# A change to a kernel

A Trainium2 kernel in raw Bass. Each change is traced through the code before it is run; then its result is given, and at the end why.

## The inputs

From the reference program:

~~~python
kernel_name = 'mk_adj_resnorm_d2_adj_r2_97ec63'
~~~

The reference program's inputs, by name, type and shape:

~~~text
x: float32 [4096, 512]
adj: float32 [4096, 4096]
L0_gnn_key: float32 [4096, 512]
L0_gnn_value: float32 [4096, 512]
L0_gnn_Wq: float32 [512, 512]
L0_gnn_bq: float32 [512]
L0_gnn_Wk: float32 [512, 512]
L0_gnn_bk: float32 [512]
L0_gnn_Wv: float32 [512, 512]
L0_gnn_bv: float32 [512]
L0_gnn_Wm: float32 [512, 512]
L0_gnn_bm: float32 [512]
L1_gnn_W: float32 [512, 512]
L1_gnn_b: float32 [512]
~~~

## The kernel

This version passes the check below. Parts that the changes do not touch are left out, as marked.

~~~python
import concourse.bass as bass
from concourse import mybir
from contextlib import ExitStack
fp32 = mybir.dt.float32
f32r = mybir.dt.float32r
fp16 = mybir.dt.float16
bf16 = mybir.dt.bfloat16
ALU = mybir.AluOpType
ACT = mybir.ActivationFunctionType
AX = mybir.AxisListType
HI, LO = 0, 1
PASSES = ((HI, HI), (LO, HI), (HI, LO))
def wait(eng, sem, value):
    if not isinstance(value, int) or value > 0:
        eng.wait_ge(sem, value)
def attention_then_aggregation(nc, x, adj, key, value, wq, bq, wk, bk, wv, bv, wm, bm, w1, b1, out):
    N, D = x.shape
    P = 128
    KD = D // P
    NT = N // P
    HALF = N // 2
    MT = HALF // P
    C = 512
    MC = HALF // C
    TC = C // P
    SCALE = 1.0 / float(N) ** 0.5
    EPS_SCORE = 1e-5
    MASKED = -1e9
    EPS_LN = 1e-5
    ctx = ExitStack()
    def sb(scope, name, shape, dt):
        return scope.enter_context(nc.sbuf_tensor(name, shape, dt))
    def sem(name):
        return ctx.enter_context(nc.semaphore(name))
    t_dram = nc.dram_tensor("t_dram", [NT, P, 2 * D], fp32).ap()
    kt_dram = nc.dram_tensor("kt_dram", [P, 2, KD, HALF], fp32).ap()
    vp_dram = nc.dram_tensor("vp_dram", [P, 2, MT, D], fp32).ap()
    o_dram = nc.dram_tensor("o_dram", [N, D], fp32).ap()
    adj_bf = nc.dram_tensor("adj_bf", [N, N], bf16).ap()
    z_dram = nc.dram_tensor("z_dram", [N, D], fp32).ap()
    with ctx:
        ps = ctx.enter_context(nc.psum_tensor("ps", [P, 8, C], fp32))
        ident = sb(ctx, "ident", [P, P], fp32)
        c_all = sb(ctx, "c_all", [P, NT], fp32)
# ... lines 45 to 49 left out
        KT = sb(resident, "KT", [P, 2, KD, HALF], f32r)
        VP = sb(resident, "VP", [P, 2, MT, D], f32r)
        prep = resident.enter_context(ExitStack())
        Aq = sb(prep, "Aq", [P, 2, KD, D], f32r)
        Wvm = sb(prep, "Wvm", [P, 2, KD, D], f32r)
        bq_k = sb(prep, "bq_k", [P, D], fp32)
        bk_q = sb(prep, "bk_q", [P, D], fp32)
        bqbk = sb(prep, "bqbk", [P, 1], fp32)
        raw = ExitStack()
        wa = sb(raw, "wa", [P, KD, D], fp32)
        wb = sb(raw, "wb", [P, KD, D], fp32)
        wc = sb(raw, "wc", [P, KD, D], fp32)
        wd = sb(raw, "wd", [P, KD, D], fp32)
        bcol = sb(raw, "bcol", [P, 3, KD], fp32)
        brep = sb(raw, "brep", [P, 3, KD, P], fp32)
# ... lines 65 to 70 left out
        s_rmm, s_rout = sem("bias_rows_made"), sem("bias_rows_out")
# ... lines 72 to 74 left out
        with nc.Block() as block:
            @block.gpsimd
            def _(pool):
                nc.gpsimd.memset(ident[:, :], 0.0).then_inc(s_ident, 1)
                nc.gpsimd.memset(ones[:, :], 1.0).then_inc(s_one, 1)
                pool.wait_ge(s_ident, 1)
                nc.gpsimd.affine_select(out=ident[:, :], in_=ident[:, :], compare_op=ALU.not_equal, fill=1.0,
                                        base=0, pattern=[[-1, P]], channel_multiplier=1).then_inc(s_ident, 1)
            @block.sync
            def _(sp):
                for e in range(KD):
                    sp.dma_start(wa[:, e, :], wq[e * P:(e + 1) * P, :]).then_inc(s_w[e], 16)
                    sp.dma_start(wb[:, e, :], wk[e * P:(e + 1) * P, :]).then_inc(s_w[e], 16)
                with nc.allow_non_contiguous_dma(reason="three bias vectors, once"):
                    for n, b in enumerate((bq, bk, bv)):
                        sp.dma_start(bcol[:, n, :], b.rearrange("(k p) -> p k", p=P)).then_inc(s_bc, 16)
                sp.dma_start(bias_o[:, :], bm.rearrange("(a n) -> a n", a=1).to_broadcast([P, D])).then_inc(s_bm, 16)
                sp.dma_start(wc[:, :, :], wv.rearrange("(e p) d -> p e d", p=P)).then_inc(s_wv, 16)
                sp.dma_start(wd[:, :, :], wm.rearrange("(o p) e -> p o e", p=P)).then_inc(s_wm, 16)
            @block.tensor
            def _(pe):
                for e in range(KD):
                    pe.wait_ge(s_w[e], 32)
                    for d in range(KD):
                        last = nc.tensor.matmul(ps[:, d, :], wa[:, e, d * P:(d + 1) * P], wb[:, e, :],
                                                start=(e == 0), stop=(e == KD - 1))
                        if e == KD - 1:
                            last.then_inc(s_amm, 1)
                pe.wait_ge(s_rep, 3)
                for bank, b, w in ((4, 0, wb), (5, 1, wa)):
                    for e in range(KD):
                        last = nc.tensor.matmul(ps[:, bank, :], brep[:, b, e, :], w[:, e, :],
                                                start=(e == 0), stop=(e == KD - 1))
                    last.then_inc(s_rmm, 1)
                for e in range(KD):
                    last = nc.tensor.matmul(ps[:, 6, 0:1], brep[:, 0, e, :], bcol[:, 1, e:e + 1],
                                            start=(e == 0), stop=(e == KD - 1))
                last.then_inc(s_rmm, 1)
                pe.wait_ge(s_wm, 16)
                pe.wait_ge(s_wv, 16)
                pe.wait_ge(s_ident, 2)
                pe.wait_ge(s_alo, KD)
                for e in range(KD):
                    for o in range(KD):
                        last = nc.tensor.transpose(ps[:, e, o * P:(o + 1) * P], wd[:, o, e * P:(e + 1) * P], ident[:, :])
                    last.then_inc(s_wmt, 1)
                pe.wait_ge(s_wmc, KD)
                pe.wait_ge(s_rout, 3)
                for d in range(KD):
                    for e in range(KD):
                        last = nc.tensor.matmul(ps[:, 4 + d, :], wc[:, e, d * P:(d + 1) * P], wb[:, e, :],
                                                start=(e == 0), stop=(e == KD - 1))
                    last.then_inc(s_vmm, 1)
                for e in range(KD):
                    last = nc.tensor.matmul(ps[:, 0, :], brep[:, 2, e, :], wb[:, e, :],
                                            start=(e == 0), stop=(e == KD - 1))
                last.then_inc(s_bmm, 1)
            @block.scalar
            def _(act):
                act.wait_ge(s_bc, 48)
                act.wait_ge(s_one, 1)
                for b in range(3):
                    for e in range(KD):
                        last = nc.scalar.activation(brep[:, b, e, :], ones[:, :], ACT.Copy, scale=bcol[:, b, e:e + 1])
                    last.then_inc(s_rep, 1)
                for d in range(KD):
                    act.wait_ge(s_amm, d + 1)
                    nc.scalar.activation(Aq[:, HI, d, :], ps[:, d, :], ACT.Copy, scale=SCALE).then_inc(s_ahi, 1)
                act.wait_ge(s_rmm, 3)
                for e in range(KD):
                    act.wait_ge(s_wmt, e + 1)
                    nc.scalar.activation(wb[:, e, :], ps[:, e, :], ACT.Copy).then_inc(s_wmc, 1)
                for d in range(KD):
                    act.wait_ge(s_vmm, d + 1)
                    nc.scalar.activation(Wvm[:, HI, d, :], ps[:, 4 + d, :], ACT.Copy).then_inc(s_vhi, 1)
            @block.vector
            def _(dve):
                for d in range(KD):
                    dve.wait_ge(s_ahi, d + 1)
                    nc.vector.scalar_tensor_tensor(out=Aq[:, LO, d, :], in0=ps[:, d, :], scalar=SCALE,
                                                   in1=Aq[:, HI, d, :].bitcast(fp32), op0=ALU.mult,
                                                   op1=ALU.subtract).then_inc(s_alo, 1)
                dve.wait_ge(s_rmm, 3)
                nc.vector.tensor_scalar(bq_k[:, :], ps[:, 4, :], SCALE, None, ALU.mult).then_inc(s_rout, 1)
                nc.vector.tensor_scalar(bk_q[:, :], ps[:, 5, :], SCALE, None, ALU.mult).then_inc(s_rout, 1)
                nc.vector.tensor_scalar(bqbk[:, :], ps[:, 6, 0:1], SCALE, None, ALU.mult).then_inc(s_rout, 1)
                for d in range(KD):
                    dve.wait_ge(s_vhi, d + 1)
                    nc.vector.tensor_tensor(Wvm[:, LO, d, :], ps[:, 4 + d, :], Wvm[:, HI, d, :].bitcast(fp32),
                                            ALU.subtract).then_inc(s_vlo, 1)
                dve.wait_ge(s_bmm, 1)
                dve.wait_ge(s_bm, 16)
                nc.vector.tensor_tensor(bias_o[:, :], ps[:, 0, :], bias_o[:, :], ALU.add).then_inc(s_bout, 1)
        raw.close()
        work = ExitStack()
        rows_a = sb(work, "rows_a", [P, 2, D], fp32)
        rows_b = sb(work, "rows_b", [P, 2, D], fp32)
        srcT = sb(work, "srcT", [P, 2, 2, D], f32r)
        t_full = sb(work, "t_full", [P, 2, D], fp32)
        t_split = sb(work, "t_split", [P, 2, 2 * D], f32r)
        c_tmp = sb(work, "c_tmp", [P, 2], fp32)
        xu = sb(work, "xu", [P, D], fp32)
        a_in = [sem("a_in%d" % b) for b in range(2)]
        b_in = [sem("b_in%d" % b) for b in range(2)]
        k_tr, k_hi, k_lo = sem("k_tr"), sem("k_hi"), sem("k_lo")
        v_tr, vt_hi, vt_lo = sem("v_tr"), sem("vt_hi"), sem("vt_lo")
        v_mm, vp_hi, vp_lo = sem("v_mm"), sem("vp_hi"), sem("vp_lo")
        kt_st, vp_st = sem("kt_st"), sem("vp_st")
        x_tr, xt_hi, xt_lo = sem("x_tr"), sem("xt_hi"), sem("xt_lo")
        c_sum, c_out = sem("c_sum"), sem("c_out")
        t_mm, t_add, t_tr, t_hi, t_lo = [sem(n) for n in ("t_mm", "t_add", "t_tr", "t_hi", "t_lo")]
        t_st = [sem("t_st%d" % b) for b in range(2)]
        BA, BB, BC = 0, 2, 4
        def transposes(bank, source, slot):
            for k in range(KD):
                last = nc.tensor.transpose(ps[:, bank, k * P:(k + 1) * P], source[:, slot, k * P:(k + 1) * P], ident[:, :])
            return last
        def project(bank, slot, w):
            n = 0
            for s, m in PASSES:
                for k in range(KD):
                    last = nc.tensor.matmul(ps[:, bank, :], srcT[:, slot, s, k * P:(k + 1) * P], w[:, m, k, :],
                                            start=(n == 0), stop=(n == 3 * KD - 1))
                    n += 1
            return last
        with nc.Block() as block:
            @block.sync
            def _(sp):
                def kv_loads(i, section):
                    half = (1 - section) * HALF
                    for b in range(2):
                        g = section * MT + 2 * i + b
                        wait(sp, k_tr, g - 1)
                        sp.dma_start(rows_a[:, b, :], key[bass.ds(half + (2 * i + b) * P, P), :]).then_inc(a_in[b], 16)
                        wait(sp, v_tr, g - 1)
                        sp.dma_start(rows_b[:, b, :], value[bass.ds(half + (2 * i + b) * P, P), :]).then_inc(b_in[b], 16)
                def x_loads(i):
                    for b in range(2):
                        g = 2 * i + b
                        wait(sp, x_tr, g - 1)
                        wait(sp, c_sum, g - 1)
                        sp.dma_start(rows_a[:, b, :], x[bass.ds(g * P, P), :]).then_inc(a_in[b], 16)
                kv_loads(0, 0)
                with sp.Fori(1, MT // 2) as i:
                    kv_loads(i, 0)
                sp.wait_ge(k_tr, MT)
                x_loads(0)
                sp.wait_ge(vp_lo, MT)
                with sp.Fori(1, NT // 2) as i:
                    sp.dma_start(vp_dram[:, :, bass.ds(i - 1, 1), :],
                                 VP[:, :, bass.ds(i - 1, 1), :].bitcast(fp32)).then_inc(vp_st, 16)
                    x_loads(i)
                sp.dma_start(vp_dram[:, :, MT - 1, :], VP[:, :, MT - 1, :].bitcast(fp32)).then_inc(vp_st, 16)
                sp.wait_ge(x_tr, NT)
                sp.wait_ge(c_sum, NT)
                kv_loads(0, 1)
                with sp.Fori(1, MT // 2) as i:
                    kv_loads(i, 1)
            @block.tensor
            def _(pe):
                def kv_project(g, b):
                    pe.wait_ge(vt_lo, g + 1)
                    wait(pe, vp_lo, g - 1)
                    project(BC + b, b, Wvm).then_inc(v_mm, 1)
                def kv_step(i, section, first):
                    for b in range(2):
                        g = section * MT + 2 * i + b
                        pe.wait_ge(a_in[b], 16 * (section * (MT // 2 + NT // 2) + i + 1))
                        wait(pe, k_lo, g - 1)
                        transposes(BA + b, rows_a, b).then_inc(k_tr, 1)
                        pe.wait_ge(b_in[b], 16 * (section * MT // 2 + i + 1))
                        wait(pe, vt_lo, g - 1)
                        transposes(BB + b, rows_b, b).then_inc(v_tr, 1)
                        if not (first and b == 0):
                            kv_project(g - 1, 1 - b)
                def kv(section):
                    for i in range(2):
                        kv_step(i, section, i == 0)
                    with pe.Fori(2, MT // 2) as i:
                        kv_step(i, section, False)
                    kv_project((section + 1) * MT - 1, 1)
                def x_step(g, b, i):
                    if i is not None:
                        pe.wait_ge(a_in[b], 16 * (MT // 2 + i + 1))
                        wait(pe, xt_lo, g - 1)
                        transposes(BA + b, rows_a, b).then_inc(x_tr, 1)
                    if not isinstance(g, int) or 1 <= g <= NT:
                        pe.wait_ge(xt_lo, g)
                        wait(pe, t_add, g - 2)
                        project(BC + 1 - b, 1 - b, Aq).then_inc(t_mm, 1)
                    if not isinstance(g, int) or g >= 2:
                        pe.wait_ge(t_add, g - 1)
                        wait(pe, t_lo, g - 3)
                        transposes(BB + b, t_full, b).then_inc(t_tr, 1)
                pe.wait_ge(s_ident, 2)
                kv(0)
                pe.wait_ge(k_lo, MT)
                pe.wait_ge(vp_lo, MT)
                for i in range(2):
                    for b in range(2):
                        x_step(2 * i + b, b, i)
                with pe.Fori(2, NT // 2) as i:
                    for b in range(2):
                        x_step(2 * i + b, b, i)
                for b in range(2):
                    x_step(NT + b, b, None)
                pe.wait_ge(xt_lo, NT)
                pe.wait_ge(t_add, NT)
                pe.wait_ge(t_lo, NT)
                kv(1)
            @block.scalar
            def _(act):
                def kv_value_out(g, tile, b):
                    act.wait_ge(v_mm, g + 1)
                    nc.scalar.activation(VP[:, HI, tile, :], ps[:, BC + b, :], ACT.Copy).then_inc(vp_hi, 1)
                def kv_step(i, section, first):
                    for b in range(2):
                        tile = 2 * i + b
                        g = section * MT + tile
                        act.wait_ge(k_tr, g + 1)
                        nc.scalar.activation(KT[:, HI, :, bass.ts(tile, P)],
                                             ps[:, BA + b, :].rearrange("p (k n) -> p k n", n=P),
                                             ACT.Copy).then_inc(k_hi, 1)
                        act.wait_ge(v_tr, g + 1)
                        wait(act, v_mm, g - 1)
                        nc.scalar.activation(srcT[:, b, HI, :], ps[:, BB + b, :], ACT.Copy).then_inc(vt_hi, 1)
                        if not (first and b == 0):
                            kv_value_out(g - 1, tile - 1, 1 - b)
                def kv(section):
                    for i in range(2):
                        kv_step(i, section, i == 0)
                    with act.Fori(2, MT // 2) as i:
                        kv_step(i, section, False)
                    kv_value_out((section + 1) * MT - 1, MT - 1, 1)
                def x_step(g, b, inside):
                    if inside:
                        act.wait_ge(x_tr, g + 1)
                        wait(act, t_mm, g - 1)
                        nc.scalar.activation(srcT[:, b, HI, :], ps[:, BA + b, :], ACT.Copy).then_inc(xt_hi, 1)
                    if not isinstance(g, int) or g >= 2:
                        act.wait_ge(t_tr, g - 1)
                        return True
                    return False
                kv(0)
                act.wait_ge(v_mm, MT)
                for b in range(2):
                    x_step(b, b, True)
                for b in range(2):
                    x_step(2 + b, b, True)
                    nc.scalar.activation(t_split[:, b, 0:D], ps[:, BB + b, :], ACT.Copy).then_inc(t_hi, 1)
                with act.Fori(2, NT // 2) as i:
                    for b in range(2):
                        x_step(2 * i + b, b, True)
                        act.wait_ge(t_st[b], 16 * (i - 1))
                        nc.scalar.activation(t_split[:, b, 0:D], ps[:, BB + b, :], ACT.Copy).then_inc(t_hi, 1)
                for b in range(2):
                    x_step(NT + b, b, False)
                    act.wait_ge(t_st[b], 16 * (NT // 2 - 1))
                    nc.scalar.activation(t_split[:, b, 0:D], ps[:, BB + b, :], ACT.Copy).then_inc(t_hi, 1)
                act.wait_ge(kt_st, 16 * 2 * KD * MC)
                act.wait_ge(vp_st, 16 * MT)
                kv(1)
            @block.vector
            def _(dve):
                def kv_value_out(g, tile, b):
                    dve.wait_ge(vp_hi, g + 1)
                    nc.vector.tensor_tensor(VP[:, LO, tile, :], ps[:, BC + b, :], VP[:, HI, tile, :].bitcast(fp32),
                                            ALU.subtract).then_inc(vp_lo, 1)
                def kv_step(i, section, first):
                    for b in range(2):
                        tile = 2 * i + b
                        g = section * MT + tile
                        dve.wait_ge(k_hi, g + 1)
                        nc.vector.tensor_tensor(KT[:, LO, :, bass.ts(tile, P)],
                                                ps[:, BA + b, :].rearrange("p (k n) -> p k n", n=P),
                                                KT[:, HI, :, bass.ts(tile, P)].bitcast(fp32),
                                                ALU.subtract).then_inc(k_lo, 1)
                        dve.wait_ge(vt_hi, g + 1)
                        nc.vector.tensor_tensor(srcT[:, b, LO, :], ps[:, BB + b, :], srcT[:, b, HI, :].bitcast(fp32),
                                                ALU.subtract).then_inc(vt_lo, 1)
                        if not (first and b == 0):
                            kv_value_out(g - 1, tile - 1, 1 - b)
                def kv(section):
                    for i in range(2):
                        kv_step(i, section, i == 0)
                    with dve.Fori(2, MT // 2) as i:
                        kv_step(i, section, False)
                    kv_value_out((section + 1) * MT - 1, MT - 1, 1)
                def x_step(g, b, i):
                    if i is not None:
                        dve.wait_ge(xt_hi, g + 1)
                        nc.vector.tensor_tensor(srcT[:, b, LO, :], ps[:, BA + b, :], srcT[:, b, HI, :].bitcast(fp32),
                                                ALU.subtract).then_inc(xt_lo, 1)
                        wait(dve, c_out, g - 1)
                        nc.vector.tensor_tensor_reduce(out=xu[:, :], in0=rows_a[:, b, :], in1=bk_q[:, :], scale=1.0,
                                                       scalar=bqbk[:, 0:1], op0=ALU.mult, op1=ALU.add,
                                                       accum_out=c_tmp[:, b:b + 1]).then_inc(c_sum, 1)
                    if not isinstance(g, int) or 1 <= g <= NT:
                        dve.wait_ge(t_mm, g)
                        wait(dve, t_tr, g - 2)
                        nc.vector.tensor_tensor(t_full[:, 1 - b, :], ps[:, BC + 1 - b, :], bq_k[:, :],
                                                ALU.add).then_inc(t_add, 1)
                    if i is not None:
                        dve.wait_ge(c_sum, g + 1)
                        nc.vector.tensor_copy(c_all[:, bass.ds(g, 1)], c_tmp[:, b:b + 1]).then_inc(c_out, 1)
                    if not isinstance(g, int) or g >= 2:
                        dve.wait_ge(t_hi, g - 1)
                        nc.vector.tensor_tensor(t_split[:, b, D:2 * D], ps[:, BB + b, :],
                                                t_split[:, b, 0:D].bitcast(fp32), ALU.subtract).then_inc(t_lo, 1)
                kv(0)
                for i in range(2):
                    for b in range(2):
                        x_step(2 * i + b, b, i)
                with dve.Fori(2, NT // 2) as i:
                    for b in range(2):
                        x_step(2 * i + b, b, i)
                for b in range(2):
                    x_step(NT + b, b, None)
                kv(1)
            @block.gpsimd
            def _(pool):
                for c in range(MC):
                    pool.wait_ge(k_lo, TC * (c + 1))
                    for s in (HI, LO):
                        for k in range(KD):
                            pool.dma_start(kt_dram[:, s, k, c * C:(c + 1) * C],
                                           KT[:, s, k, c * C:(c + 1) * C].bitcast(fp32)).then_inc(kt_st, 16)
                with pool.Fori(0, NT // 2) as i:
                    for b in range(2):
                        pool.wait_ge(t_lo, 2 * i + b + 1)
                        pool.dma_start(t_dram[2 * i + b, :, :], t_split[:, b, :].bitcast(fp32)).then_inc(t_st[b], 16)
                for b in range(2):
                    pool.wait_ge(t_st[b], 16 * (NT // 2))
        work.close()
        prep.close()
        work = ExitStack()
# ... lines 411 to 445 left out
        BS, BP, BO = 0, 4, 6
        with nc.Block() as block:
            @block.sync
            def _(sp):
                def loads(g, n, b, half):
                    wait(sp, s_mm, MC * (g - 1))
                    sp.dma_start(t_in[:, b, :, :].rearrange("p s d -> p (s d)").bitcast(fp32), t_dram[n, :, :])\
                      .then_inc(q_in[b], 16)
# ... lines 454 to 457 left out
                def loads_x_o(n, b):
                    sp.dma_start(x_in[:, b, :], x[bass.ds(n * P, P), :]).then_inc(xo_in[b], 16)
                    sp.dma_start(o_in[:, b, :], o_dram[bass.ds(n * P, P), :]).then_inc(xo_in[b], 16)
                def store(g, n, b, half):
                    sp.wait_ge(o_out, g + 1)
                    dst = z_dram if half == 1 else o_dram
                    sp.dma_start(dst[bass.ds(n * P, P), :], z_out[:, b, :]).then_inc(o_st[b], 16)
                for n in range(3):
                    loads(n, n, n % 2, 0)
# ... lines 467 to 473 left out
                for c in range(MC):
                    sp.wait_ge(s_mm, MC * (NT - 1) + c + 1)
                    sp.dma_start(KT[:, :, :, c * C:(c + 1) * C].rearrange("p s k n -> p (s k) n").bitcast(fp32),
                                 kt_dram[:, :, :, c * C:(c + 1) * C].rearrange("p s k n -> p (s k) n"))\
# ... lines 478 to 482 left out
                for c in range(MC):
                    if c == 2:
                        loads(NT + 2, 2, 0, 1)
                    sp.dma_start(VP[:, :, c * TC:(c + 1) * TC, :].bitcast(fp32),
                                 vp_dram[:, :, c * TC:(c + 1) * TC, :]).then_inc(vp_in[c], 16)
                store(NT - 1, NT - 1, 1, 0)
                for b in range(2):
# ... lines 490 to 505 left out
            @block.gpsimd
            def _(pool):
                for half in range(2):
                    with pool.Fori(0, NT // 2) as i:
                        for b in range(2):
                            pool.wait_ge(s_adj, MC * (half * NT + 2 * i + b + 1))
                            pool.dma_start(adj_bf[bass.ds((2 * i + b) * P, P), half * HALF:(half + 1) * HALF],
                                           adj_rows[:, b, :]).then_inc(ab_st[b], 16)
                for b in range(2):
                    pool.wait_ge(ab_st[b], 16 * NT)
# ... lines 516 to 762 left out
        work = ExitStack()
        WT = sb(work, "WT", [P, 2, KD, D], f32r)
# ... lines 765 to 770 left out
        QUARTER = N // 4
        QT = QUARTER // P
        adjT = sb(work, "adjT", [P, 4, QT, C], bf16)
        G = sb(work, "G", [P, 2, KD, C], f32r)
# ... lines 775 to 796 left out
        BG, BF = 0, 6
        NB = N // C
        FIRST_F, NEXT_F = 2, 3
        with nc.Block() as block:
            @block.sync
            def _(sp):
                def z_group(i, b):
                    wait(sp, x1_lo, TC * (2 * i + b - 1))
                    sp.dma_start(z_in[:, b, :, :],
                                 z_dram[bass.ds((2 * i + b) * C, C), :].rearrange("(k p) d -> p k d", p=P))\
                      .then_inc(zg_in[b], 16)
                def adj_quarter(nb, q):
                    sp.dma_start_transpose(adjT[:, q, :, :], adj_bf[bass.ds(nb * C, C), q * QUARTER:(q + 1) * QUARTER])\
                      .then_inc(aq_in[q], 16)
                for i in range(NB // 2):
                    for b in range(2):
                        z_group(i, b)
                        if b == 0:
                            adj_quarter(0, i)
                    if i == 0:
                        sp.dma_start(w_raw[:, :, :], w1.rearrange("(o p) e -> p o e", p=P)).then_inc(w_in, 16)
                        sp.dma_start(b1_rep[:, :], b1.rearrange("(a n) -> a n", a=1).to_broadcast([P, D])).then_inc(b1_in, 16)
                with sp.Fori(1, NB) as nb:
                    for q in range(4):
                        if q < 3:
                            sp.wait_ge(a_use, 3 * (nb - 1) + q + 1)
                        else:
                            sp.wait_ge(g_mm, KD * nb)
                        adj_quarter(nb, q)
# ... lines 826 to 991 left out
            def _(pool):
                def z_load(t, b):
                    pool.dma_start(zf[:, b, :], z_dram[bass.ds(t * P, P), :]).then_inc(zf_in[b], 16)
                def store(t, b):
                    pool.wait_ge(f_res, t + 1)
                    pool.dma_start(out[bass.ds(t * P, P), :], res[:, b, :]).then_inc(out_st[b], 16)
                for b in range(2):
                    z_load(b, b)
                with pool.Fori(0, NT // 2 - 1) as i:
                    for b in range(2):
                        store(2 * i + b, b)
                        z_load(2 * i + 2 + b, b)
                for b in range(2):
                    store(NT - 2 + b, b)
                for b in range(2):
                    pool.wait_ge(out_st[b], 16 * (NT // 2))
        work.close()
_INS = ["x", "adj", "L0_gnn_key", "L0_gnn_value", "L0_gnn_Wq", "L0_gnn_bq", "L0_gnn_Wk", "L0_gnn_bk", "L0_gnn_Wv",
        "L0_gnn_bv", "L0_gnn_Wm", "L0_gnn_bm", "L1_gnn_W", "L1_gnn_b"]
def kernel(**inputs):
# ... lines 1012 to 1016 left out
    for name in _INS:
        a = _np.ascontiguousarray(inputs[name])
        arrays["in_" + name] = a
        args.append(nc.dram_tensor("in_" + name, a.shape, mybir.dt.from_np(a.dtype), kind="ExternalInput").ap())
    args.append(nc.dram_tensor("out_0", (4096, 512), fp32, kind="ExternalOutput").ap())
# ... lines 1022 to 1025 left out
~~~

## The check

Each version is built for the chip and then run in the instruction-level simulator with its race detector on. The run must end, and the outputs must be finite and agree with the reference within bounds. A version can fail by a data race, a semaphore race, a deadlock, NaN or inf, wrong values, a read of memory that it has not written, or a refusal by the build. The simulator fills memory that was never written with NaN and refuses most reads of bytes that still belong to an earlier tile. The race detector takes semaphore waits and drains, with what follows from them, as order. Queue order serves between TensorE's matmuls and transposes, except in the row-tile case below; on another engine it does not order a compute instruction's write after an earlier compute instruction's read, whatever the distance. It also counts as data races, when nothing orders them, two engines on one PSUM bank and 32-partition quadrant, reads included; two matmuls from different row tiles of one tiling mode into one bank and quadrant; and two Pool instructions in which different Q7 cores both read or both write the same 16 partitions, the cores being counted from each operand's start partition. A wait on an engine's compute instruction covers its earlier compute instructions. Most reads of SBUF or PSUM bytes last written under another tensor's name are refused, padding included.

## Change 1, to the kernel above

~~~diff
--- before.py
+++ after.py
@@ -52,7 +52,7 @@
         prep = resident.enter_context(ExitStack())
         Aq = sb(prep, "Aq", [P, 2, KD, D], f32r)
         Wvm = sb(prep, "Wvm", [P, 2, KD, D], f32r)
-        bq_k = sb(prep, "bq_k", [P, D], fp32)
+        bq_k = sb(prep, "bq_k", [P, KD], fp32)
         bk_q = sb(prep, "bk_q", [P, D], fp32)
         bqbk = sb(prep, "bqbk", [P, 1], fp32)
         raw = ExitStack()
@@ -101,11 +101,15 @@
                         if e == KD - 1:
                             last.then_inc(s_amm, 1)
                 pe.wait_ge(s_rep, 3)
-                for bank, b, w in ((4, 0, wb), (5, 1, wa)):
+                for d in range(KD):
                     for e in range(KD):
-                        last = nc.tensor.matmul(ps[:, bank, :], brep[:, b, e, :], w[:, e, :],
+                        last = nc.tensor.matmul(ps[:, 4, d:d + 1], wb[:, e, d * P:(d + 1) * P], bcol[:, 0, e:e + 1],
                                                 start=(e == 0), stop=(e == KD - 1))
-                    last.then_inc(s_rmm, 1)
+                last.then_inc(s_rmm, 1)
+                for e in range(KD):
+                    last = nc.tensor.matmul(ps[:, 5, :], brep[:, 1, e, :], wa[:, e, :],
+                                            start=(e == 0), stop=(e == KD - 1))
+                last.then_inc(s_rmm, 1)
                 for e in range(KD):
                     last = nc.tensor.matmul(ps[:, 6, 0:1], brep[:, 0, e, :], bcol[:, 1, e:e + 1],
                                             start=(e == 0), stop=(e == KD - 1))
@@ -155,7 +159,7 @@
                                                    in1=Aq[:, HI, d, :].bitcast(fp32), op0=ALU.mult,
                                                    op1=ALU.subtract).then_inc(s_alo, 1)
                 dve.wait_ge(s_rmm, 3)
-                nc.vector.tensor_scalar(bq_k[:, :], ps[:, 4, :], SCALE, None, ALU.mult).then_inc(s_rout, 1)
+                nc.vector.tensor_scalar(bq_k[:, :], ps[:, 4, 0:KD], SCALE, None, ALU.mult).then_inc(s_rout, 1)
                 nc.vector.tensor_scalar(bk_q[:, :], ps[:, 5, :], SCALE, None, ALU.mult).then_inc(s_rout, 1)
                 nc.vector.tensor_scalar(bqbk[:, :], ps[:, 6, 0:1], SCALE, None, ALU.mult).then_inc(s_rout, 1)
                 for d in range(KD):
@@ -169,37 +173,46 @@
         work = ExitStack()
         rows_a = sb(work, "rows_a", [P, 2, D], fp32)
         rows_b = sb(work, "rows_b", [P, 2, D], fp32)
-        srcT = sb(work, "srcT", [P, 2, 2, D], f32r)
-        t_full = sb(work, "t_full", [P, 2, D], fp32)
-        t_split = sb(work, "t_split", [P, 2, 2 * D], f32r)
+        valueT = sb(work, "valueT", [P, 2, 2, D], f32r)
         c_tmp = sb(work, "c_tmp", [P, 2], fp32)
         xu = sb(work, "xu", [P, D], fp32)
         a_in = [sem("a_in%d" % b) for b in range(2)]
         b_in = [sem("b_in%d" % b) for b in range(2)]
+        x_tr, xt_hi, xt_lo = sem("x_tr"), sem("xt_hi"), sem("xt_lo")
+        c_sum, c_out = sem("c_sum"), sem("c_out")
+        t_mm, t_hi, t_lo = sem("t_mm"), sem("t_hi"), sem("t_lo")
+        t_st = [sem("t_st%d" % b) for b in range(2)]
         k_tr, k_hi, k_lo = sem("k_tr"), sem("k_hi"), sem("k_lo")
         v_tr, vt_hi, vt_lo = sem("v_tr"), sem("vt_hi"), sem("vt_lo")
         v_mm, vp_hi, vp_lo = sem("v_mm"), sem("vp_hi"), sem("vp_lo")
         kt_st, vp_st = sem("kt_st"), sem("vp_st")
-        x_tr, xt_hi, xt_lo = sem("x_tr"), sem("xt_hi"), sem("xt_lo")
-        c_sum, c_out = sem("c_sum"), sem("c_out")
-        t_mm, t_add, t_tr, t_hi, t_lo = [sem(n) for n in ("t_mm", "t_add", "t_tr", "t_hi", "t_lo")]
-        t_st = [sem("t_st%d" % b) for b in range(2)]
         BA, BB, BC = 0, 2, 4
+        NG = N // C
+        def xT(slot, s):
+            return VP[:, s, slot * KD:(slot + 1) * KD, :]
+        def queries(slot, s):
+            return VP[:, s, 2 * KD + slot * TC:2 * KD + (slot + 1) * TC, :]
         def transposes(bank, source, slot):
             for k in range(KD):
                 last = nc.tensor.transpose(ps[:, bank, k * P:(k + 1) * P], source[:, slot, k * P:(k + 1) * P], ident[:, :])
             return last
-        def project(bank, slot, w):
-            n = 0
-            for s, m in PASSES:
-                for k in range(KD):
-                    last = nc.tensor.matmul(ps[:, bank, :], srcT[:, slot, s, k * P:(k + 1) * P], w[:, m, k, :],
-                                            start=(n == 0), stop=(n == 3 * KD - 1))
-                    n += 1
-            return last
+        def group_loop(eng, group):
+            for b in range(2):
+                group(b, b, True)
+            with eng.Fori(1, NG // 2 - 1) as i:
+                for b in range(2):
+                    group(2 * i + b, b, True)
+            for b in range(2):
+                group(NG - 2 + b, b, b == 0)
         with nc.Block() as block:
             @block.sync
             def _(sp):
+                def x_loads(i):
+                    for b in range(2):
+                        n = 2 * i + b
+                        wait(sp, x_tr, n - 1)
+                        wait(sp, c_sum, n - 1)
+                        sp.dma_start(rows_a[:, b, :], x[bass.ds(n * P, P), :]).then_inc(a_in[b], 16)
                 def kv_loads(i, section):
                     half = (1 - section) * HALF
                     for b in range(2):
@@ -208,88 +221,99 @@
                         sp.dma_start(rows_a[:, b, :], key[bass.ds(half + (2 * i + b) * P, P), :]).then_inc(a_in[b], 16)
                         wait(sp, v_tr, g - 1)
                         sp.dma_start(rows_b[:, b, :], value[bass.ds(half + (2 * i + b) * P, P), :]).then_inc(b_in[b], 16)
-                def x_loads(i):
-                    for b in range(2):
-                        g = 2 * i + b
-                        wait(sp, x_tr, g - 1)
-                        wait(sp, c_sum, g - 1)
-                        sp.dma_start(rows_a[:, b, :], x[bass.ds(g * P, P), :]).then_inc(a_in[b], 16)
-                kv_loads(0, 0)
-                with sp.Fori(1, MT // 2) as i:
-                    kv_loads(i, 0)
-                sp.wait_ge(k_tr, MT)
                 x_loads(0)
-                sp.wait_ge(vp_lo, MT)
                 with sp.Fori(1, NT // 2) as i:
-                    sp.dma_start(vp_dram[:, :, bass.ds(i - 1, 1), :],
-                                 VP[:, :, bass.ds(i - 1, 1), :].bitcast(fp32)).then_inc(vp_st, 16)
                     x_loads(i)
-                sp.dma_start(vp_dram[:, :, MT - 1, :], VP[:, :, MT - 1, :].bitcast(fp32)).then_inc(vp_st, 16)
                 sp.wait_ge(x_tr, NT)
                 sp.wait_ge(c_sum, NT)
-                kv_loads(0, 1)
-                with sp.Fori(1, MT // 2) as i:
-                    kv_loads(i, 1)
+                for section in range(2):
+                    kv_loads(0, section)
+                    with sp.Fori(1, MT // 2) as i:
+                        kv_loads(i, section)
             @block.tensor
             def _(pe):
-                def kv_project(g, b):
+                def x_turn(G, j):
+                    n = TC * G + j
+                    pe.wait_ge(a_in[j % 2], 8 * (TC * G + j - j % 2 + 2))
+                    wait(pe, xt_lo, n - 1)
+                    transposes(BA + j % 2, rows_a, j % 2).then_inc(x_tr, 1)
+                def query_features(G, b, e):
+                    pe.wait_ge(xt_lo, TC * (G + 1))
+                    wait(pe, t_lo, KD * (G - 1) + e + 1)
+                    n = 0
+                    for s, m in PASSES:
+                        for k in range(KD):
+                            last = nc.tensor.matmul(ps[:, BC + e, :], Aq[:, m, k, e * P:(e + 1) * P], xT(b, s)[:, k, :],
+                                                    start=(n == 0), stop=(n == 3 * KD - 1))
+                            n += 1
+                    last.then_inc(t_mm, 1)
+                def group(G, b, turn_next):
+                    for e in range(KD):
+                        if turn_next:
+                            x_turn(G + 1, e)
+                        query_features(G, b, e)
+                def value_project(g, b):
                     pe.wait_ge(vt_lo, g + 1)
                     wait(pe, vp_lo, g - 1)
-                    project(BC + b, b, Wvm).then_inc(v_mm, 1)
-                def kv_step(i, section, first):
-                    for b in range(2):
-                        g = section * MT + 2 * i + b
-                        pe.wait_ge(a_in[b], 16 * (section * (MT // 2 + NT // 2) + i + 1))
+                    n = 0
+                    for s, m in PASSES:
+                        for k in range(KD):
+                            last = nc.tensor.matmul(ps[:, BC + b, :], valueT[:, b, s, k * P:(k + 1) * P], Wvm[:, m, k, :],
+                                                    start=(n == 0), stop=(n == 3 * KD - 1))
+                            n += 1
+                    last.then_inc(v_mm, 1)
+                def kv_chunk(section, c):
+                    for j in range(TC):
+                        b = j % 2
+                        g = section * MT + TC * c + j
+                        pair = section * MT // 2 + TC // 2 * c + j // 2 + 1
+                        pe.wait_ge(a_in[b], 16 * (NT // 2 + pair))
                         wait(pe, k_lo, g - 1)
                         transposes(BA + b, rows_a, b).then_inc(k_tr, 1)
-                        pe.wait_ge(b_in[b], 16 * (section * MT // 2 + i + 1))
+                        pe.wait_ge(b_in[b], 16 * pair)
                         wait(pe, vt_lo, g - 1)
                         transposes(BB + b, rows_b, b).then_inc(v_tr, 1)
-                        if not (first and b == 0):
-                            kv_project(g - 1, 1 - b)
-                def kv(section):
-                    for i in range(2):
-                        kv_step(i, section, i == 0)
-                    with pe.Fori(2, MT // 2) as i:
-                        kv_step(i, section, False)
-                    kv_project((section + 1) * MT - 1, 1)
-                def x_step(g, b, i):
-                    if i is not None:
-                        pe.wait_ge(a_in[b], 16 * (MT // 2 + i + 1))
-                        wait(pe, xt_lo, g - 1)
-                        transposes(BA + b, rows_a, b).then_inc(x_tr, 1)
-                    if not isinstance(g, int) or 1 <= g <= NT:
-                        pe.wait_ge(xt_lo, g)
-                        wait(pe, t_add, g - 2)
-                        project(BC + 1 - b, 1 - b, Aq).then_inc(t_mm, 1)
-                    if not isinstance(g, int) or g >= 2:
-                        pe.wait_ge(t_add, g - 1)
-                        wait(pe, t_lo, g - 3)
-                        transposes(BB + b, t_full, b).then_inc(t_tr, 1)
+                        if not (isinstance(g, int) and g == 0):
+                            value_project(g - 1, 1 - b)
                 pe.wait_ge(s_ident, 2)
-                kv(0)
-                pe.wait_ge(k_lo, MT)
-                pe.wait_ge(vp_lo, MT)
-                for i in range(2):
-                    for b in range(2):
-                        x_step(2 * i + b, b, i)
-                with pe.Fori(2, NT // 2) as i:
-                    for b in range(2):
-                        x_step(2 * i + b, b, i)
-                for b in range(2):
-                    x_step(NT + b, b, None)
+                for j in range(TC):
+                    x_turn(0, j)
+                group_loop(pe, group)
                 pe.wait_ge(xt_lo, NT)
-                pe.wait_ge(t_add, NT)
-                pe.wait_ge(t_lo, NT)
-                kv(1)
+                pe.wait_ge(t_lo, KD * NG - 2)
+                for section in range(2):
+                    kv_chunk(section, 0)
+                    with pe.Fori(1, MC) as c:
+                        kv_chunk(section, c)
+                value_project(NT - 1, 1)
             @block.scalar
             def _(act):
-                def kv_value_out(g, tile, b):
+                def x_out(G, b, j):
+                    act.wait_ge(x_tr, TC * G + j + 1)
+                    wait(act, t_mm, KD * (G - 1))
+                    nc.scalar.activation(xT(b, HI)[:, :, j * P:(j + 1) * P],
+                                         ps[:, BA + j % 2, :].rearrange("p (k n) -> p k n", n=P),
+                                         ACT.Copy).then_inc(xt_hi, 1)
+                def group(G, b, turn_next):
+                    for e in range(KD):
+                        if turn_next:
+                            x_out(G + 1, 1 - b, e)
+                        act.wait_ge(t_mm, KD * G + e + 1)
+                        if not isinstance(G, int) or G >= 2:
+                            act.wait_ge(t_st[b], 16 * (G - b))
+                        nc.scalar.activation(queries(b, HI)[:, :, e * P:(e + 1) * P],
+                                             ps[:, BC + e, :].rearrange("p (j n) -> p j n", n=P),
+                                             ACT.Identity, bias=bq_k[:, e:e + 1]).then_inc(t_hi, 1)
+                def value_out(g, tile, b):
                     act.wait_ge(v_mm, g + 1)
                     nc.scalar.activation(VP[:, HI, tile, :], ps[:, BC + b, :], ACT.Copy).then_inc(vp_hi, 1)
-                def kv_step(i, section, first):
-                    for b in range(2):
-                        tile = 2 * i + b
+                def kv_chunk(section, c):
+                    if section == 1:
+                        act.wait_ge(kt_st, 16 * 2 * KD * (c + 1))
+                        act.wait_ge(vp_st, 16 * (c + 1))
+                    for j in range(TC):
+                        b = j % 2
+                        tile = TC * c + j
                         g = section * MT + tile
                         act.wait_ge(k_tr, g + 1)
                         nc.scalar.activation(KT[:, HI, :, bass.ts(tile, P)],
@@ -297,52 +321,58 @@
                                              ACT.Copy).then_inc(k_hi, 1)
                         act.wait_ge(v_tr, g + 1)
                         wait(act, v_mm, g - 1)
-                        nc.scalar.activation(srcT[:, b, HI, :], ps[:, BB + b, :], ACT.Copy).then_inc(vt_hi, 1)
-                        if not (first and b == 0):
-                            kv_value_out(g - 1, tile - 1, 1 - b)
-                def kv(section):
-                    for i in range(2):
-                        kv_step(i, section, i == 0)
-                    with act.Fori(2, MT // 2) as i:
-                        kv_step(i, section, False)
-                    kv_value_out((section + 1) * MT - 1, MT - 1, 1)
-                def x_step(g, b, inside):
-                    if inside:
-                        act.wait_ge(x_tr, g + 1)
-                        wait(act, t_mm, g - 1)
-                        nc.scalar.activation(srcT[:, b, HI, :], ps[:, BA + b, :], ACT.Copy).then_inc(xt_hi, 1)
-                    if not isinstance(g, int) or g >= 2:
-                        act.wait_ge(t_tr, g - 1)
-                        return True
-                    return False
-                kv(0)
-                act.wait_ge(v_mm, MT)
-                for b in range(2):
-                    x_step(b, b, True)
-                for b in range(2):
-                    x_step(2 + b, b, True)
-                    nc.scalar.activation(t_split[:, b, 0:D], ps[:, BB + b, :], ACT.Copy).then_inc(t_hi, 1)
-                with act.Fori(2, NT // 2) as i:
-                    for b in range(2):
-                        x_step(2 * i + b, b, True)
-                        act.wait_ge(t_st[b], 16 * (i - 1))
-                        nc.scalar.activation(t_split[:, b, 0:D], ps[:, BB + b, :], ACT.Copy).then_inc(t_hi, 1)
-                for b in range(2):
-                    x_step(NT + b, b, False)
-                    act.wait_ge(t_st[b], 16 * (NT // 2 - 1))
-                    nc.scalar.activation(t_split[:, b, 0:D], ps[:, BB + b, :], ACT.Copy).then_inc(t_hi, 1)
-                act.wait_ge(kt_st, 16 * 2 * KD * MC)
-                act.wait_ge(vp_st, 16 * MT)
-                kv(1)
+                        nc.scalar.activation(valueT[:, b, HI, :], ps[:, BB + b, :], ACT.Copy).then_inc(vt_hi, 1)
+                        if not isinstance(tile, int) or tile > 0:
+                            value_out(g - 1, tile - 1, 1 - b)
+                        elif section == 1:
+                            value_out(g - 1, MT - 1, 1 - b)
+                for j in range(TC):
+                    x_out(0, 0, j)
+                group_loop(act, group)
+                for section in range(2):
+                    kv_chunk(section, 0)
+                    if section == 0:
+                        for b in range(2):
+                            act.wait_ge(t_st[b], 16 * NG)
+                    with act.Fori(1, MC) as c:
+                        kv_chunk(section, c)
+                value_out(NT - 1, MT - 1, 1)
             @block.vector
             def _(dve):
-                def kv_value_out(g, tile, b):
+                def x_out(G, b, j):
+                    n = TC * G + j
+                    dve.wait_ge(xt_hi, n + 1)
+                    nc.vector.tensor_tensor(xT(b, LO)[:, :, j * P:(j + 1) * P],
+                                            ps[:, BA + j % 2, :].rearrange("p (k n) -> p k n", n=P),
+                                            xT(b, HI)[:, :, j * P:(j + 1) * P].bitcast(fp32),
+                                            ALU.subtract).then_inc(xt_lo, 1)
+                    wait(dve, c_out, n - 1)
+                    nc.vector.tensor_tensor_reduce(out=xu[:, :], in0=rows_a[:, j % 2, :], in1=bk_q[:, :], scale=1.0,
+                                                   scalar=bqbk[:, 0:1], op0=ALU.mult, op1=ALU.add,
+                                                   accum_out=c_tmp[:, j % 2:j % 2 + 1]).then_inc(c_sum, 1)
+                def c_keep(n, b):
+                    dve.wait_ge(c_sum, n + 1)
+                    nc.vector.tensor_copy(c_all[:, bass.ds(n, 1)], c_tmp[:, b:b + 1]).then_inc(c_out, 1)
+                def group(G, b, turn_next):
+                    for e in range(KD):
+                        if turn_next:
+                            x_out(G + 1, 1 - b, e)
+                        dve.wait_ge(t_hi, KD * G + e + 1)
+                        nc.vector.scalar_tensor_tensor(out=queries(b, LO)[:, :, e * P:(e + 1) * P],
+                                                       in0=ps[:, BC + e, :].rearrange("p (j n) -> p j n", n=P),
+                                                       scalar=bq_k[:, e:e + 1],
+                                                       in1=queries(b, HI)[:, :, e * P:(e + 1) * P].bitcast(fp32),
+                                                       op0=ALU.add, op1=ALU.subtract).then_inc(t_lo, 1)
+                        if turn_next:
+                            c_keep(TC * (G + 1) + e, e % 2)
+                def value_out(g, tile, b):
                     dve.wait_ge(vp_hi, g + 1)
                     nc.vector.tensor_tensor(VP[:, LO, tile, :], ps[:, BC + b, :], VP[:, HI, tile, :].bitcast(fp32),
                                             ALU.subtract).then_inc(vp_lo, 1)
-                def kv_step(i, section, first):
-                    for b in range(2):
-                        tile = 2 * i + b
+                def kv_chunk(section, c):
+                    for j in range(TC):
+                        b = j % 2
+                        tile = TC * c + j
                         g = section * MT + tile
                         dve.wait_ge(k_hi, g + 1)
                         nc.vector.tensor_tensor(KT[:, LO, :, bass.ts(tile, P)],
@@ -350,61 +380,43 @@
                                                 KT[:, HI, :, bass.ts(tile, P)].bitcast(fp32),
                                                 ALU.subtract).then_inc(k_lo, 1)
                         dve.wait_ge(vt_hi, g + 1)
-                        nc.vector.tensor_tensor(srcT[:, b, LO, :], ps[:, BB + b, :], srcT[:, b, HI, :].bitcast(fp32),
+                        nc.vector.tensor_tensor(valueT[:, b, LO, :], ps[:, BB + b, :], valueT[:, b, HI, :].bitcast(fp32),
                                                 ALU.subtract).then_inc(vt_lo, 1)
-                        if not (first and b == 0):
-                            kv_value_out(g - 1, tile - 1, 1 - b)
-                def kv(section):
-                    for i in range(2):
-                        kv_step(i, section, i == 0)
-                    with dve.Fori(2, MT // 2) as i:
-                        kv_step(i, section, False)
-                    kv_value_out((section + 1) * MT - 1, MT - 1, 1)
-                def x_step(g, b, i):
-                    if i is not None:
-                        dve.wait_ge(xt_hi, g + 1)
-                        nc.vector.tensor_tensor(srcT[:, b, LO, :], ps[:, BA + b, :], srcT[:, b, HI, :].bitcast(fp32),
-                                                ALU.subtract).then_inc(xt_lo, 1)
-                        wait(dve, c_out, g - 1)
-                        nc.vector.tensor_tensor_reduce(out=xu[:, :], in0=rows_a[:, b, :], in1=bk_q[:, :], scale=1.0,
-                                                       scalar=bqbk[:, 0:1], op0=ALU.mult, op1=ALU.add,
-                                                       accum_out=c_tmp[:, b:b + 1]).then_inc(c_sum, 1)
-                    if not isinstance(g, int) or 1 <= g <= NT:
-                        dve.wait_ge(t_mm, g)
-                        wait(dve, t_tr, g - 2)
-                        nc.vector.tensor_tensor(t_full[:, 1 - b, :], ps[:, BC + 1 - b, :], bq_k[:, :],
-                                                ALU.add).then_inc(t_add, 1)
-                    if i is not None:
-                        dve.wait_ge(c_sum, g + 1)
-                        nc.vector.tensor_copy(c_all[:, bass.ds(g, 1)], c_tmp[:, b:b + 1]).then_inc(c_out, 1)
-                    if not isinstance(g, int) or g >= 2:
-                        dve.wait_ge(t_hi, g - 1)
-                        nc.vector.tensor_tensor(t_split[:, b, D:2 * D], ps[:, BB + b, :],
-                                                t_split[:, b, 0:D].bitcast(fp32), ALU.subtract).then_inc(t_lo, 1)
-                kv(0)
-                for i in range(2):
-                    for b in range(2):
-                        x_step(2 * i + b, b, i)
-                with dve.Fori(2, NT // 2) as i:
-                    for b in range(2):
-                        x_step(2 * i + b, b, i)
-                for b in range(2):
-                    x_step(NT + b, b, None)
-                kv(1)
+                        if not isinstance(tile, int) or tile > 0:
+                            value_out(g - 1, tile - 1, 1 - b)
+                        elif section == 1:
+                            value_out(g - 1, MT - 1, 1 - b)
+                for j in range(TC):
+                    x_out(0, 0, j)
+                    c_keep(j, j % 2)
+                group_loop(dve, group)
+                for section in range(2):
+                    kv_chunk(section, 0)
+                    with dve.Fori(1, MC) as c:
+                        kv_chunk(section, c)
+                value_out(NT - 1, MT - 1, 1)
             @block.gpsimd
             def _(pool):
+                with pool.Fori(0, NG // 2) as i:
+                    for b in range(2):
+                        G = 2 * i + b
+                        pool.wait_ge(t_lo, KD * (G + 1))
+                        for s in (HI, LO):
+                            pool.dma_start(t_dram[bass.ds(TC * G, TC), :, s * D:(s + 1) * D].rearrange("j p d -> p j d"),
+                                           queries(b, s).bitcast(fp32)).then_inc(t_st[b], 16)
                 for c in range(MC):
+                    wait(pool, kt_st, 16 * 2 * KD * c)
+                    wait(pool, vp_st, 16 * c)
                     pool.wait_ge(k_lo, TC * (c + 1))
                     for s in (HI, LO):
                         for k in range(KD):
                             pool.dma_start(kt_dram[:, s, k, c * C:(c + 1) * C],
                                            KT[:, s, k, c * C:(c + 1) * C].bitcast(fp32)).then_inc(kt_st, 16)
-                with pool.Fori(0, NT // 2) as i:
-                    for b in range(2):
-                        pool.wait_ge(t_lo, 2 * i + b + 1)
-                        pool.dma_start(t_dram[2 * i + b, :, :], t_split[:, b, :].bitcast(fp32)).then_inc(t_st[b], 16)
-                for b in range(2):
-                    pool.wait_ge(t_st[b], 16 * (NT // 2))
+                    pool.wait_ge(vp_lo, TC * (c + 1))
+                    pool.dma_start(vp_dram[:, :, c * TC:(c + 1) * TC, :],
+                                   VP[:, :, c * TC:(c + 1) * TC, :].bitcast(fp32)).then_inc(vp_st, 16)
+                pool.wait_ge(kt_st, 16 * 2 * KD * MC)
+                pool.wait_ge(vp_st, 16 * MC)
         work.close()
         prep.close()
         work = ExitStack()
~~~

### Trace

**Step 1. The hunks, in order.**
- `bq_k` shrinks from `[P, D]` to `[P, KD]`.
- Setup PE: bank 4 gets four one-column results from `wb` and `bcol`; bank 5 keeps its row form; `s_rmm` is touched.
- Setup DVE: `bq_k` reads `ps[:, 4, 0:KD]`.
- Buffers: `srcT`, `t_full` and `t_split` go and `valueT` comes. `t_add` and `t_tr` go. `xT` and `queries` are views of `VP`. `group_loop` is new.
- SP: x loads come first, then both kv sections; the `vp_dram` stores leave this queue.
- PE, ACT, DVE: the x phase works in groups of 512 rows on banks 0, 1 and 4 to 7; kv works in chunks of four tiles.
- Pool: stores `queries`, then per chunk `KT` and `VP`, on `t_st`, `kt_st` and `vp_st`, with closing waits.

Constants: the output is (4096, 512), so N = 4096, D = 512, KD = 4, NT = 32, HALF = 2048, MT = 16, C = 512, MC = 4, TC = 4, NG = 8.

**Step 2. Setup bias.** For d = 0..3, four matmuls accumulate into `ps[:, 4, d:d + 1]`. Does the start for d = 1 spoil column 0? The Trainium skill's PSUM page says the first matmul of a group clears the bank's written bits, not its data, and group d = 0 is already complete. The sum is finished, so its value stays. `bcol` is ordered through `pe.wait_ge(s_rep, 3)`, since ACT waited `s_bc, 48` first. `s_rmm` still ends at 3: one for bank 4, one for bank 5, one for bank 6.

**Step 3. Views and layout.** `xT` covers VP tiles 0-3 and 4-7, `queries` tiles 8-11 and 12-15, so nothing overlaps within 16 tiles. `Aq[:, m, k, e*P:(e+1)*P]` as stationary against `xT(b, s)[:, k, :]` gives feature chunk e by 512 rows, in bank 4+e. The store puts it at `t_dram[4G+j, p, s*D + e*P + n]`, the layout that the removed `t_split` had. `bq_k[:, e:e + 1]` is one value per feature partition, as the ACT bias and DVE scalar need. DVE's `scalar_tensor_tensor` has only one PSUM tensor input.

**Step 4. x loads and turns.** The PE wait is `8 * (TC * G + j - j % 2 + 2)`: n = 0 and 1 give 16, n = 2 gives 32, n = 4 gives 48, n = 31 gives 256. Slot loads match, 16 per slot. SP reloads slot n%2 after `x_tr` and `c_sum` reach n-1, so tile n-2 has been consumed. Bank BA+n%2 is rewritten after `xt_lo` n-1, and DVE's LO follows ACT's HI.

**Step 5. Group recurrence.** The unrolled groups are 0 and 1, the loop i = 1, 2 gives 2..5, then 6 and 7. Turns run for groups 1..7. Could ACT overwrite an xT slot still being read? For group 2 it waits `t_mm` 4, hence group 0's matmuls are complete. For group 7 it waits 24, hence groups 0..5. PE's bank wait for G = 2, e = 1 is `t_lo` 6, which is group 1's e = 1. For a cycle, take G = 2, e = 0: PE needs `xt_lo` 11 for the turn and 12 for the matmul, both supplied by turns made in group 1. No cycle arises.

**Step 6. DVE scratch.** `xu` is written per tile. `c_keep(n)` waits `c_sum` n+1 before the next reduce, and this orders the rewrite. `c_tmp` reuse waits `c_out` n-1, which is the copy of tile n-2.

**Step 7. Query stores.** Each group adds 32 to `t_st[b]`. ACT waits `16 * (G - b)`: G = 2 gives 32, G = 3 gives 32, G = 6 and 7 give 96. Three earlier groups on the slot make 96. The final count is 128 = `16 * NG`, which ACT waits for before chunk 1 of section 0. Tiles 8 to 15 are therefore free when value outputs arrive there.

**Step 8. Transition to kv.** Does `t_lo, KD * NG - 2` = 30 suffice? Counts 29 and 30 are banks 4 and 5 of group 7. kv uses banks 0 to 5, and pending DVE work sits on 6 and 7. ACT passed `t_mm` 32, so writes to VP tiles 0-2 follow all xT reads.

**Step 9. kv counts.** `pair` for section 1, c = 3, j = 3 is 8+6+1+1 = 16. The waits are `a_in` 16·32 = 512 and `b_in` 256, which 16 x loads plus 16 key loads, and 16 value loads, supply. At section 1, tile 0, PE projects g = 15 from slot 1 and ACT writes tile 15.

**Step 10. Reuse by section 1.** ACT waits `kt_st` 128(c+1) and `vp_st` 16(c+1) at the chunk's start. Chunk c writes VP tiles 4c-1 to 4c+2, all inside stored chunks; at c = 0 tile 15 belongs to section 0 and is still to be stored. Pool's chunk 3 needs `vp_lo` 16, reachable after ACT passes its chunk 0 waits of 128 and 16. Pool itself waits for the prior chunk's counts, so later stores cannot fill earlier waits.

**Step 11. Pool's closing waits.** How high do the semaphores go? `kt_st`: 4 chunks × 8 DMAs × 16 = 512, equal to `16 * 2 * KD * MC`. `vp_st`: the sole remaining increment is
`VP[:, :, c * TC:(c + 1) * TC, :].bitcast(fp32)).then_inc(vp_st, 16)`
once per c in `range(MC)`. It gives 16, 32, 48, 64 and stops. The removed SP stores were per tile, 16 of them, reaching 256. The last line is `pool.wait_ge(vp_st, 16 * MT)`, that is 256. ACT's highest wait is 16·4 = 64, consistent with per-chunk stores. Could another engine supply the missing 192? SP's two `vp_st` stores are both deleted, and no other printed line in this block increments it. The semaphore is created with this work scope, and all the block's lines are printed. Pool stays at this wait for ever, and the block cannot end.

**Step 12. Space.** `t_full` and `t_split` disappear and `valueT` has `srcT`'s shape, so SBUF use falls.

**Step 13. Weighing.** Buffer reuse, bank reuse and the transition waits hold in the traced trips, with no race or illegal operand found before the end of the block. The one fault is certain on every schedule: `vp_st` tops out at 64 against a wait for 256. The forecast is a hang on the Pool queue at the close of the projection block.

Verdict before the run: it deadlocks (chance of passing: 2 in 100).

### Result

The version passed the check.

## Why change 1 passed

A near version failed with a semaphore race:

~~~text
SemaphoreRace: Activation (I-1693) waits for semaphore $146 kt_st >= 128, which can be met by Pool (I-2485) (incremented it to 16), Pool (I-2486) (incremented it to 32), Pool (I-2487) (incremented it to 48), Pool (I-2488) (incremented it to 64), Pool (I-2489) (incremented it to 80), Pool (I-2490) (incremented it to 96), Pool (I-2491) (incremented it to 112), Pool (I-2492) (incremented it to 128) and also by Pool (I-2511) (incremented it to 336), Pool (I-2512) (incremented it to 352), Pool (I-2513) (incremented it to 368), Pool (I-2514) (incremented it to 384), Pool (I-2518) (incremented it to 400), Pool (I-2519) (incremented it to 416), Pool (I-2520) (incremented it to 432), Pool (I-2521) (i [cut]
~~~

From that version to this one:

~~~diff
--- before.py
+++ after.py
@@ -406,4 +406,6 @@
                                            queries(b, s).bitcast(fp32)).then_inc(t_st[b], 16)
                 for c in range(MC):
+                    wait(pool, kt_st, 16 * 2 * KD * c)
+                    wait(pool, vp_st, 16 * c)
                     pool.wait_ge(k_lo, TC * (c + 1))
                     for s in (HI, LO):
~~~

The most fragile place is the overlap of Pool's section 0 stores with ACT's section 1 overwrites. ACT waits `act.wait_ge(kt_st, 16 * 2 * KD * (c + 1))` and `act.wait_ge(vp_st, 16 * (c + 1))`, so chunk 0 may be overwritten once `kt_st` reads 128 and `vp_st` reads 16. Every chunk counts on the same two semaphores.

The near version had only `k_lo` and `vp_lo` waits between chunks. Those show that the data was computed, not that earlier stores had landed. Its message says that ACT's wait for 128 can be met by I-2485 to I-2492, the eight DMAs of chunk 0, and also by increments such as I-2511 (336) and I-2518 (400), which fall in chunks 2 and 3.

The added `wait(pool, kt_st, 16 * 2 * KD * c)` and `wait(pool, vp_st, 16 * c)` hold chunk c until all earlier stores are counted: 128 and 16 before chunk 1, 384 and 48 before chunk 3. Only chunk 0 can then supply ACT's first counts. The message decides the race. The Trainium skill's DMA page gives the same rule: with two DMAs in flight on one semaphore, a wait can pass before the earlier one has landed. The near version was not run on a chip.

The trace in hindsight. The forecast was wrong at step 11, which took the closing Pool wait on `vp_st` as a demand for 256 and called it a certain hang. Its recount of the supply holds: one DMA per trip of `for c in range(MC)`, `.then_inc(vp_st, 16)`, four trips, 64 in all. A wait for 256 could never end on that supply, but the change contains no such wait. Step 11 misquotes the last line: the diff prints `pool.wait_ge(vp_st, 16 * MC)`, which is 64 and equals the supply, not `16 * MT`. The step should have reread the constant, and checked it against ACT's per-chunk `16 * (c + 1)`, whose last value is 64, before building a verdict on it. Step 13 repeats the error.

Step 10 did reach the real risk: "Pool itself waits for the prior chunk's counts, so later stores cannot fill earlier waits." It gave that one sentence and neither quoted the two waits nor worked out their values. The counts of 512 on `kt_st` in step 11 and 128 on each `t_st` in step 7 agree with the code.

To carry over. When a change lets an engine wait on partial counts of a semaphore shared by several batches of DMAs, check for each wait that the increments of later batches are ordered after the wait or after the increments that it counts.
